# A change to a kernel

A Trainium2 kernel in raw Bass. Each change is traced through the code before it is run; then its result is given, and at the end why.

## The inputs

From the reference program:

~~~python
kernel_name = 'mk_gnn_preln_d2_gnn_r32_714f70'
~~~

The reference program's inputs, by name, type and shape:

~~~text
x: float32 [3125, 128]
src: int32 [53125]
dst: int32 [53125]
L0_gnn_W_in: float32 [128, 128]
L0_gnn_b_in: float32 [128]
L0_gnn_W1: float32 [128, 256]
L0_gnn_b1: float32 [256]
L0_gnn_W2: float32 [256, 128]
L0_gnn_b2: float32 [128]
L0_gnn_clearance: float32 [1]
L1_gnn_W1: float32 [128, 128]
L1_gnn_b1: float32 [128]
L1_gnn_W2: float32 [128, 128]
L1_gnn_b2: float32 [128]
~~~

## The kernel

This version passes the check below. Parts that the changes do not touch are left out, as marked.

~~~python
from contextlib import ExitStack
import concourse.bass as bass
from concourse import mybir
F32 = mybir.dt.float32
F16 = mybir.dt.float16
I32 = mybir.dt.int32
BF16 = mybir.dt.bfloat16
ALU = mybir.AluOpType
ACT = mybir.ActivationFunctionType
AX = mybir.AxisListType
NODES = 3125
P = 128
FULL = NODES // P
LAST = NODES - FULL * P
TILES = FULL + 1
SHORT = TILES - 1
STACK = 64
EDGES = 53125
FEAT = 128
HID = 256
STEPS = 12
DT = 0.5
EPS = 1e-5
GROUP_TILES = 4
GROUPS = [(0, 4), (4, 4), (8, 4), (12, 4), (16, 4), (21, 4), (20, 1)]
NG = len(GROUPS)
TAIL = NG - 1
SPANS = [(k0 * P, min(nt * P, NODES - k0 * P)) for k0, nt in GROUPS]
K_ORDER = [(k, g) for g, (k0, nt) in enumerate(GROUPS[:TAIL]) for k in range(k0, k0 + nt) if k != SHORT]
K_ORDER += [(SHORT, TAIL - 1), (GROUPS[TAIL][0], TAIL)]
K_FIRST = [e for e in K_ORDER if e[0] != SHORT] + [e for e in K_ORDER if e[0] == SHORT]
FIRST_BANK = [7, 6, 0, 1, 2, 6, 7]
HEAD = 2 * GROUP_TILES
LAST_HEAD = GROUP_TILES
WIN = 5
WINDOWS = NODES // WIN
WQ = 125
WCOLS = WINDOWS // WQ
WROW = TILES * WIN
SLOTS = 128
CHUNK = EDGES // WQ
BANK_WIN = 4
BANKS = 3
BATCH = BANKS * BANK_WIN
BATCHES = WINDOWS // BATCH
RUN = 2
EVERY = 4
TURN_AT = [2 + EVERY * g for g in range(NG)]
PROD_AT = [b + EVERY // 2 for b in TURN_AT]
LO_AT = [b + 4 for b in PROD_AT]
ENTRY_BATCHES = (LO_AT[-1] + 2) // 2 * 2
EARLY_TILES = 2
EARLY = EARLY_TILES * (BATCHES - ENTRY_BATCHES)
EARLY_PARTS = [(0, min(EARLY, FULL)), (0, max(EARLY - FULL, 0))]
PACK = 4096
LANES = 32
BLOCK = NODES // 5
HALVES = [(0, 313), (313, BLOCK - 313)]
SUB = 5
TURNS = CHUNK // SUB
OPEN = 1
SCRATCH = TILES * FEAT + 512 + 128 + 1024 + 256 + 512
SPLIT_TOP = 14
LN_SCALE = 2.0**11
ROW_BOUND = 12.0
def gnn_kernel(nc, x, src, dst, W_in, b_in, W1, b1, W2, b2, clearance, G1, gb1, G2, gb2, out):
    ctx = ExitStack()
    with ctx:
        def sb(name, shape, dt):
            return ctx.enter_context(nc.sbuf_tensor(name, shape, dt))
        def sem(name):
            return ctx.enter_context(nc.semaphore(name))
        rdeg_dram = nc.dram_tensor("rdeg_scratch", (NODES,), F32).ap()
        dinv_dram = nc.dram_tensor("dinv_scratch", (NODES,), F32).ap()
        deg_dram = nc.dram_tensor("deg_scratch", (NODES,), F32).ap()
        packed_dram = nc.dram_tensor("packed_scratch", (EDGES,), I32).ap()
        x2_dram = nc.dram_tensor("x2_scratch", (NODES, FEAT), F32).ap()
        rest_dram = nc.dram_tensor("rest_scratch", (TILES, P, NODES), F16).ap()
        adj_flat = sb("adj", [P, TILES * NODES + 1], F16)
        adj = adj_flat[:, 0:TILES * NODES].rearrange("p (k d) -> p k d", k=TILES)
        state = sb("state", [P, TILES, FEAT], F32)
        hi = sb("hi", [P, TILES, FEAT], F16)
        lo = sb("lo", [P, TILES, FEAT], F16)
# ... lines 84 to 89 left out
        ident = sb("ident", [P, P], F32)
# ... lines 91 to 93 left out
        scratch = sb("scratch", [128, SCRATCH], F32)
        at = [0]
        def col(n):
            at[0] += n
            return cols[:, at[0] - n:at[0]]
        decay = col(1)
        keep = col(1)
        now_keep = col(1)
        first_scale = col(1)
# ... lines 103 to 105 left out
        bound = col(STEPS + 1)
        pow2 = col(STEPS + 1)
        scale = col(STEPS + 1)
        unscale = col(STEPS + 1)
# ... lines 110 to 113 left out
        ln_a = col(TILES)
        ln_b = col(TILES)
# ... lines 116 to 132 left out
        ones_all = scratch[:, o + 2 * FEAT:o + 3 * FEAT]
        o += 1280
        act_out = scratch[:, o:o + 512]
        stats = scratch[:, o:o + TILES * 6].rearrange("p (k s) -> p k s", s=6)
        assert o + 512 == SCRATCH
        half = scratch[:, :].bitcast(F16)
        nl, nr = 128 * BATCH, WROW * BATCH
# ... lines 140 to 148 left out
        key_l = half[:, o:o + WINDOWS]
        key_r = half[:, o + 626:o + 626 + WINDOWS]
        o += 1252
        assert o <= SCRATCH * 2
        late = adj_flat[:, 0:(TILES - 1) * NODES].bitcast(F32).rearrange("p (r c) -> p r c", c=NODES)
        terms = STACK + 1
        halves = [late[0:terms, 8, c:c + FEAT // 2].bitcast(BF16) for c in range(1302, 1302 + 2 * FEAT, FEAT // 2)]
# ... lines 156 to 180 left out
        roomi = adj_flat[0:WQ, :].bitcast(I32)
        o = [0]
        def place(n, like=room):
            o[0] += n
            return like[:, o[0] - n:o[0]]
# ... lines 186 to 194 left out
        start_f = place(WCOLS)
        start_i = place(WCOLS, roomi)
        wfirst = place(WCOLS)
        wbase = place(WCOLS)
        junk = place(WCOLS * CHUNK).rearrange("p (g c) -> p g c", g=WCOLS)
        n = WCOLS * SLOTS
        wedge_i = place(n, roomi).rearrange("p (g e) -> p g e", g=WCOLS)
        wedge = place(n).rearrange("p (g e) -> p g e", g=WCOLS)
        tall, talli = adj_flat[:, :].bitcast(F32), adj_flat[:, :].bitcast(I32)
        edge_i = place(WINDOWS, talli)
        lane_i = place(WINDOWS, talli)
        row_i = place(WINDOWS, talli)
        ones16 = place(1, tall).bitcast(F16)
        o[0] += o[0] % 2
        steps16 = place((WIN + 1) * (WINDOWS + 1) // 2, tall).bitcast(F16)[:, 0:(WIN + 1) * WINDOWS].rearrange(
            "p (d q) -> p d q", d=WIN + 1)
        assert o[0] <= TILES * NODES // 2
        ps = ctx.enter_context(nc.psum_tensor("ps", [128, 8, 512], F32))
        ps_agg = [ps[:, 0, :], ps[:, 1, :], ps[:, 2, :]]
# ... lines 214 to 216 left out
        s_x = [sem(f"x_loaded{g}") for g in range(NG)]
# ... lines 218 to 220 left out
        s_decay = sem("clearance_loaded")
# ... lines 222 to 230 left out
        s_packed_out = sem("packed_edges_stored")
        s_chunk = sem("chunk_rows_ready")
        s_start = sem("window_starts_ready")
        s_wedges = [sem(f"window_edges_loaded{g}") for g in range(WCOLS)]
        s_keys = sem("window_edges_based")
        s_keysT = sem("window_edges_transposed")
        s_edge = sem("slot_edges_ready")
        s_bits = sem("slot_fields_ready")
        s_steps = sem("destination_steps_ready")
        s_counted = sem("destination_steps_summed")
# ... lines 241 to 249 left out
        s_var = sem("variances_ready")
        s_std = sem("deviations_ready")
# ... lines 252 to 256 left out
        s_kc = sem("window_keys_copied")
        s_tab = sem("scale_tables_ready")
# ... lines 259 to 317 left out
        def rows(t, dram, g):
            k0, nt = GROUPS[g]
            k1 = min(k0 + nt, FULL)
            pairs = [(t[:, k0:k1, :], dram[k0 * P:k1 * P, :].rearrange("(k p) f -> p k f", p=P))]
            if k0 + nt == TILES:
                pairs.append((t[0:LAST, SHORT, :], dram[FULL * P:NODES, :]))
            return pairs
        def parts(g):
            return 2 if sum(GROUPS[g]) == TILES else 1
        def tiles_of(t, g):
            k0, nt = GROUPS[g]
            return t[:, k0:k0 + nt, :].rearrange("p k f -> p (k f)")
        def window_layout(a):
            return a.rearrange("(g q d) -> q g d", g=WCOLS, q=WQ)
        @block.sync
        def _(sp):
# ... lines 334 to 346 left out
            p_v = packed_dram.rearrange("(p c) -> p c", c=CHUNK)
            sp.dma_start(p_v[0:112, :], packed[0:112, :]).then_inc(s_packed_out, 16)
            sp.dma_start(p_v[112:WQ, :], packed[112:WQ, :]).then_inc(s_packed_out, 16)
            for g in range(NG):
                for sbuf, dram in rows(state, x, g):
                    sp.dma_start(sbuf, dram).then_inc(s_x[g], 16)
            def store_norms(done):
                sp.dma_start(window_layout(rdeg_dram), rdeg[0:WQ, :].rearrange("p (g d) -> p g d", g=WCOLS)
                             ).then_inc(done, 16)
                sp.dma_start(window_layout(dinv_dram), dinv[0:WQ, :].rearrange("p (g d) -> p g d", g=WCOLS)
                             ).then_inc(done, 16)
            def load_norm_columns(done):
                with nc.allow_non_contiguous_dma("a column of one float per node"):
                    sp.dma_start(dinv_col[:, 0:FULL], dinv_dram[0:FULL * P].rearrange("(k p) -> p k", p=P)
                                 ).then_inc(done, 16)
                    sp.dma_start(dinv_col[0:LAST, SHORT:TILES],
                                 dinv_dram[FULL * P:NODES].rearrange("(k p) -> p k", p=LAST)).then_inc(done, 16)
# ... lines 364 to 370 left out
            with sp.If(missed != 0):
                sp.wait_ge(s_last[2], 1)
                sp.dma_start(e_raw.bitcast(I32), dst.rearrange("(p c) -> p c", c=CHUNK)).then_inc(g_in, 16)
                sp.dma_start(e_sk.bitcast(I32), src.rearrange("(p c) -> p c", c=CHUNK)).then_inc(g_in, 16)
                with sp.Fori(0, 5) as j:
                    with sp.Fori(0, TILES) as k:
# ... lines 377 to 396 left out
            for g in range(NG + 2):
                if g < NG:
                    sp.wait_ge(s_aggT, (STEPS - 1) * NG + g + 1 + OPEN)
                    for sbuf, dram in rows(xload, x, g):
                        sp.dma_start(sbuf, dram).then_inc(s_xr[g], 16)
# ... lines 402 to 419 left out
        def _(pool):
# ... lines 421 to 454 left out
            pool.wait_ge(s_terms, 1)
            pool.wait_ge(s_packed_out, 32)
            for g in range(WCOLS):
                pool.wait_ge(s_start, g + 1)
                nc.gpsimd.indirect_dma_start(
                    wedge_i[:, g, :], None, packed_dram.rearrange("(n o) -> n o", o=1),
                    bass.IndirectOffsetOnAxis(ap=start_i[:, g:g + 1], axis=0)).then_inc(s_wedges[g], 16)
            pool.wait_ge(s_ln, 1)
            for g, (k0, nt) in enumerate(GROUPS):
                for k in range(k0, k0 + nt):
                    last = nc.gpsimd.tensor_scalar(state[:, k, :], state[:, k, :], ln_a[:, k:k + 1], ln_b[:, k:k + 1],
                                                   ALU.mult, ALU.add)
                last.then_inc(s_y, 1)
            pool.wait_ge(s_flag, 1)
            missed = pool.value_load(flag[0:1, 0:1], min_val=0, max_val=1)
# ... lines 470 to 473 left out
                def stream_rest(turn, g):
                    c0, n = SPANS[g]
                    with pool.Fori(0, TILES) as k:
                        pool.wait_ge(s_restu, (turn * NG + g) * TILES + k + OPEN)
                        pool.dma_start(rest_tile[:, 0:n],
                                       rest_dram[bass.ds(k, 1), :, c0:c0 + n].rearrange("k p d -> p (k d)")
                                       ).then_inc(s_rest[g], 16)
# ... lines 481 to 484 left out
        def _(pe):
# ... lines 486 to 489 left out
                nc.tensor.matmul(ps[0:WQ, g, 0:CHUNK + 2], here[:, g * WQ:(g + 1) * WQ], chunk_d, start=True, stop=True
                                 ).then_inc(s_chunk, 1)
            pe.wait_ge(s_ident, 2)
            for g in range(WCOLS):
                pe.wait_ge(s_keys, g + 1)
                nc.tensor.transpose(ps[:, g, 0:WQ], wedge[:, g, :], ident[0:WQ, 0:WQ]).then_inc(s_keysT, 1)
            pe.wait_ge(s_steps, 1)
            for g in range(WCOLS):
                for d in range(WIN + 1):
                    mm = nc.tensor.matmul(ps[0:WQ, 6, g * (WIN + 1) + d:g * (WIN + 1) + d + 1],
                                          steps16[:, d, g * WQ:(g + 1) * WQ], ones16[:, 0:1], start=True, stop=True)
            mm.then_inc(s_counted, 1)
            def degree_total():
                pe.wait_ge(s_deg, 1)
                nc.tensor.matmul(ps[0:1, 6, 64:65], deg_sum[0:WQ, :], ones_col[0:WQ, :], start=True, stop=True
                                 ).then_inc(s_degsum, 1)
            def entry_transpose(g):
                k0, nt = GROUPS[g]
                pe.wait_ge(s_y, g + 1)
                if g == 0:
                    pe.wait_ge(s_flag, 1)
                else:
                    pe.wait_ge(s_yTc, g)
                for i in range(nt):
                    mm = nc.tensor.transpose(ps[:, 6, i * P:(i + 1) * P], state[:, k0 + i, :], ident[:, :])
                mm.then_inc(s_yT, 1)
            def entry_product(g, part):
                k0, nt = GROUPS[g]
                if part == 1:
                    for i in range(nt // 2, nt):
                        mm = nc.tensor.matmul(ps[:, 7, i * FEAT:(i + 1) * FEAT], yT[g % 2][:, i, :], w_in[:, :],
                                              start=False, stop=(i == nt - 1))
                    mm.then_inc(s_e, 1)
                    return
                pe.wait_ge(s_b_in, 64)
# ... lines 525 to 531 left out
                for i in range(nt // 2):
                    nc.tensor.matmul(ps[:, 7, i * FEAT:(i + 1) * FEAT], yT[g % 2][:, i, :], w_in[:, :],
                                     start=False, stop=False)
            def window(buf, w, bank, place):
                b, i_ = w // RUN, w % RUN
                target = bank[:, 0:BANK_WIN * WROW].rearrange("p (k c) -> p k c", k=TILES)
                return nc.tensor.matmul(target[:, :, place * WIN:(place + 1) * WIN], Lb[buf][:, b, :, i_],
                                        Rb[buf][:, b, :, i_].rearrange("p (k d) -> p k d", d=WIN),
                                        start=True, stop=True)
            def multiply(u, i):
                pe.wait_ge(s_lr[u], i + 1)
                pe.wait_ge(s_ev[u], i + OPEN)
                for w in range(BATCH):
                    mm = window(u, w, ps[:, 3 * u + w // BANK_WIN, :], w % BANK_WIN)
                mm.then_inc(s_mm[u], 1)
            for b in range(ENTRY_BATCHES):
                multiply(b % 2, b // 2)
                if b == 1:
                    degree_total()
                if b in TURN_AT:
                    entry_transpose(TURN_AT.index(b))
# ... lines 553 to 556 left out
            def first_sums(g, part):
                c0, n = SPANS[g]
                for at in range(*part):
                    k = K_FIRST[at][0]
                    for values in (hi, lo):
                        if values is hi or k != SHORT:
                            mm = nc.tensor.matmul(ps[:, FIRST_BANK[g], 0:n], values[:, k, :], adj[:, k, c0:c0 + n],
                                                  start=(at == 0 and values is hi), stop=(k == SHORT))
                return mm
# ... lines 566 to 574 left out
            with pe.If(missed != 0):
                pe.wait_ge(s_last[2], 1)
                pe.wait_ge(g_conv, 1)
                def tile_sum(j, number, left):
# ... lines 579 to 582 left out
                    with pe.Fori(0, TURNS) as c:
                        pe.wait_ge(g_ready, first + c + 1)
                        for s in range(SUB):
                            for b, (c0, n) in enumerate(HALVES):
                                mm = nc.tensor.matmul(ps[:, b, 0:n], left(s), gR[:, s, c0:c0 + n],
                                                      start=False, stop=False)
                        mm.then_inc(g_done, 1)
                    for b, (c0, n) in enumerate(HALVES):
                        mm = nc.tensor.matmul(ps[:, b, 0:n], g_zero, c625[:, c0:c0 + n], start=False, stop=True)
                    mm.then_inc(g_tile, 1)
                with pe.Fori(0, 5) as j:
                    with pe.Fori(0, TILES) as k:
# ... lines 595 to 603 left out
            def add_rest(turn, g, bank, r):
                n = SPANS[g][1]
                pe.wait_ge(s_rest[g], (turn * TILES + r + 1) * 16)
                nc.tensor.matmul(bank, hi[:, bass.ds(r, 1), :].rearrange("p k f -> p (k f)"), rest_tile[:, 0:n],
                                 start=False, stop=False)
                nc.tensor.matmul(bank, lo[:, bass.ds(r, 1), :].rearrange("p k f -> p (k f)"), rest_tile[:, 0:n],
                                 start=False, stop=False).then_inc(s_restu, 1)
# ... lines 611 to 614 left out
                def product(values, k, is_first, is_last):
                    return nc.tensor.matmul(bank, values[:, k, :], adj[:, k, c0:c0 + n], start=is_first, stop=is_last)
# ... lines 617 to 641 left out
            def hidden(t, g):
                n = SPANS[g][1]
                pe.wait_ge(s_aggT, t * NG + g + 1 + OPEN)
                pe.wait_ge(s_gelu, t * 2 * NG + (2 * g if g < TAIL else 0) + OPEN)
                for h in range(2):
                    nc.tensor.matmul(ps_hid_tail[h] if g == TAIL else ps_hid[h][:, 0:n], w1[:, h * FEAT:(h + 1) * FEAT],
                                     agg[g == TAIL][:, 0:n], start=True, stop=True).then_inc(s_hid, 1)
            def outputs(t, g):
                nt = GROUPS[g][1]
                pe.wait_ge(s_gelu, t * 2 * NG + 2 * g + 2 + OPEN)
                pe.wait_ge(s_tanh, t * NG + (g if g < TAIL else 0) + OPEN)
                for i in range(nt):
                    for h in range(2):
                        mm = nc.tensor.matmul(ps_out[g == TAIL][:, i * FEAT:(i + 1) * FEAT],
                                              hid[g == TAIL][:, h, i * P:(i + 1) * P], w2[:, h, :],
                                              start=(h == 0), stop=(h == 1))
                mm.then_inc(s_out, 1)
# ... lines 659 to 706 left out
            for layer in range(2):
                def product(g):
                    nt = GROUPS[g][1]
                    pe.wait_ge(c_aggT[layer], g + 1)
                    if 0 < g < TAIL:
                        pe.wait_ge(c_use[layer], g)
                    for i in range(nt):
                        mm = nc.tensor.matmul(ps_out[g == TAIL][:, i * FEAT:(i + 1) * FEAT],
                                              agg[g == TAIL][:, i * P:(i + 1) * P], wg[:, layer, :],
                                              start=True, stop=True)
                    mm.then_inc(c_out[layer], 1)
                if layer == 0:
                    pe.wait_ge(s_diag, 2)
                    for part in ((0, LAST_HEAD, 12), (1, 0, 12), (0, 12, 20), (1, 12, 20)):
                        edge_sums(STEPS, part[0], (c_hi[0], c_lo[0]), 0, part[1:])
                for g in range(NG):
# ... lines 723 to 730 left out
                    if layer == 0 and g == 3:
                        pe.wait_ge(s_sq, 1)
                        nc.tensor.matmul(ps[:, 7, 0:1], ones_all, top[:, 0:1], start=True, stop=True).then_inc(s_sqT, 1)
                product(TAIL)
        @block.scalar
        def _(act):
            def split_hi(group, state_count, factor):
                act.wait_ge(s_upd, state_count)
                nc.scalar.activation(tiles_of(hi, group), tiles_of(state, group), ACT.Copy, scale=factor
                                     ).then_inc(s_hi, 1)
            for done in (*s_ev, s_gelu, s_tanh):
                act.sem_inc(done, OPEN)
            with nc.allow_non_contiguous_dma("one float on every partition"):
                act.dma_start(decay, clearance.rearrange("(a f) -> a f", a=1).broadcast_to((128, 1))).then_inc(s_decay, 16)
            act.dma_start(w_in[:, :], W_in).then_inc(s_b_in, 16)
            act.wait_ge(s_b_room, 1)
            for p in (0, 32, 64):
                act.dma_start(bias[p:p + 1, 0, :], b_in.rearrange("(a f) -> a f", a=1)).then_inc(s_b_in, 16)
            act.wait_ge(s_packed_out, 32)
            act.dma_start(w1[:, :], W1).then_inc(s_w, 16)
            act.dma_start(w2[:, :, :], W2.rearrange("(h p) f -> p h f", p=FEAT)).then_inc(s_w, 16)
            act.dma_start(wg[:, 0, :], G1).then_inc(s_w, 16)
# ... lines 753 to 757 left out
                act.dma_start(b1c[:, :], b1.rearrange("(h p) -> p h", p=FEAT)).then_inc(s_w, 16)
            def slot_edges(g):
                act.wait_ge(s_keysT, g + 1)
                nc.scalar.activation(edge_i[:, g * WQ:(g + 1) * WQ], ps[:, g, 0:WQ], ACT.Relu).then_inc(s_edge, 1)
            def slot_keys(g):
                act.wait_ge(s_bits, g + 1)
                q = slice(g * WQ, (g + 1) * WQ)
                nc.scalar.activation(key_l[:, q], row_i[:, q], ACT.Copy)
                nc.scalar.activation(key_r[:, q], lane_i[:, q], ACT.Copy).then_inc(s_kc, 1)
            slot_edges(0)
            for g in range(1, WCOLS):
                slot_edges(g)
                slot_keys(g - 1)
            slot_keys(WCOLS - 1)
            act.wait_ge(s_var, 1)
            nc.scalar.activation(ln_a[:, :], ln_b[:, :], ACT.Sqrt).then_inc(s_std, 1)
            def entry_copy(g):
                nt = GROUPS[g][1]
                act.wait_ge(s_yT, g + 1)
                if g >= 2:
                    act.wait_ge(s_e, g - 1)
                nc.scalar.activation(yT[g % 2][:, 0:nt, :], ps[:, 6, 0:nt * P].rearrange("p (k f) -> p k f", f=P),
                                     ACT.Relu).then_inc(s_yTc, 1)
            def entry_tanh(g):
                act.wait_ge(s_e, g + 1)
                nc.scalar.activation(tiles_of(state, g), ps[:, 7, 0:GROUPS[g][1] * FEAT], ACT.Tanh).then_inc(s_upd, 1)
            def evict(u, i):
                act.wait_ge(s_mm[u], i + 1 + OPEN)
                nc.scalar.activation(
                    adj[:, :, bass.ds((i * 2 + u) * BATCH * WIN, BATCH * WIN)].rearrange(
                        "p k (b c) -> p b k c", b=BANKS),
                    ps[:, 3 * u:3 * u + 3, 0:BANK_WIN * WROW].rearrange(
                        "p b (k c) -> p b k c", k=TILES), ACT.Copy).then_inc(s_ev[u], 1)
            for b in range(ENTRY_BATCHES):
                evict(b % 2, b // 2)
                if b == 2:
                    act.wait_ge(s_deg1, 1)
                    nc.scalar.activation(root[0:WQ, :], root[0:WQ, :], ACT.Sqrt).then_inc(s_sqrt, 1)
                if b in TURN_AT:
                    entry_copy(TURN_AT.index(b))
# ... lines 798 to 804 left out
            nc.scalar.activation(
                adj[:, :, NODES - WIN:NODES],
                ps[:, 0, 0:BANK_WIN * WROW].rearrange("p (k c) -> p k c", k=TILES)[:, :, 0:WIN],
                ACT.Copy).then_inc(s_last[2], 1)
            act.wait_ge(s_last[2], 1)
            act.dma_start(adj[STACK:P, SHORT, :], adj[0:STACK, SHORT, :]).then_inc(s_pair, 16)
            def gelu(t, g):
                n = SPANS[g][1]
                act.wait_ge(s_out, t * NG + (g if g < TAIL else 0) + OPEN)
                for h in range(2):
                    act.wait_ge(s_hid, t * 2 * NG + 2 * g + (2 if g == TAIL else h + 1) + OPEN)
                    nc.scalar.activation(hid[g == TAIL][:, h, 0:n],
                                         ps_hid_tail[h] if g == TAIL else ps_hid[h][:, 0:n], ACT.Gelu,
                                         bias=b1c[:, h:h + 1], scale=now_unscale
                                         ).then_inc(s_gelu, 1)
            def tanh(t, g):
                n = GROUPS[g][1] * FEAT
                act.wait_ge(s_bias, t * NG + g + 1)
                act.wait_ge(s_upd, (t + 1) * NG + g)
                nc.scalar.activation(act_out[:, 0:n], ps_out[g == TAIL][:, 0:n], ACT.Tanh
                                     ).then_inc(s_tanh, 1)
            def next_hi(t, g):
                split_hi(g, (t + 1) * NG + g + 1, next_scale[:, :])
            def step(t, last):
                def norm_hi(g):
                    act.wait_ge(s_t, g + 1)
                    nc.scalar.activation(tiles_of(hi, g), tiles_of(state, g), ACT.Relu).then_inc(c_hi[0], 1)
                act.wait_ge(s_now, t + 1)
                for g in range(1, TAIL):
# ... lines 834 to 890 left out
        def _(dve):
            chain = [0]
            def link(ins):
                chain[0] += 1
                ins.then_inc(s_v, 1)
                dve.wait_ge(s_v, chain[0])
            V = nc.vector
# ... lines 898 to 916 left out
                                     ALU.add, ALU.max))
                V.tensor_scalar(start_i[:, g:g + 1], start_f[:, g:g + 1], float(EDGES - SLOTS), None, ALU.min
                                ).then_inc(s_start, 1)
            dve.wait_ge(s_decay, 16)
            link(V.tensor_scalar(keep, decay, 0.0, -DT, ALU.max, ALU.mult))
            link(V.tensor_scalar(keep, keep, 1.0, None, ALU.add))
            V.tensor_scalar(now_keep, keep, 1 / DT, None, ALU.mult)
            link(V.scalar_tensor_tensor(out=decay, in0=keep, scalar=-1.0, in1=keep, op0=ALU.mult, op1=ALU.max))
            V.memset(bound[:, 0:1], 2.0)
            link(V.memset(pow2, 1.0 / (2 * DT)))
            link(V.tensor_tensor_scan(bound[:, 1:STEPS + 1], decay.broadcast_to((128, STEPS)), pow2[:, 1:STEPS + 1], 2.0,
                                      ALU.mult, ALU.add))
            def power_of_two(dst_, inverse, src_):
                link(V.tensor_scalar(dst_.bitcast(I32), src_.bitcast(I32), 0x7F800000, None, ALU.bitwise_and))
                link(V.tensor_scalar(inverse.bitcast(I32), dst_.bitcast(I32), -1.0, float(254 << 23),
                                     ALU.mult, ALU.add))
            power_of_two(pow2, scale, bound)
            link(V.tensor_scalar(scale, scale, 2.0**SPLIT_TOP, None, ALU.mult))
            V.tensor_scalar(first_scale, scale[:, 0:1], 1 / DT, None, ALU.mult)
            V.tensor_scalar(unscale, pow2, 2.0**-SPLIT_TOP * DT, None, ALU.mult).then_inc(s_tab, 1)
            mv = mean_var[:, :].rearrange("p (k s) -> p k s", s=2)
            def row_statistics(g):
                k0, nt = GROUPS[g]
                for k in range(k0, k0 + nt):
                    last_ = V.bn_stats(stats[:, k, :], state[:, k, :])
                return last_
            def variances():
                for k in range(TILES):
                    last_ = V.bn_aggr(mv[:, k, :], stats[:, k, :])
                link(last_)
                return V.tensor_scalar(ln_b[:, :], mv[:, :, 1], EPS, None, ALU.add)
            def key_group(g):
                dve.wait_ge(s_wedges[g], 16)
                V.tensor_scalar(wedge[:, g, :], wedge_i[:, g, :], wbase[:, g:g + 1], float(LANES * 1023), ALU.subtract,
                                ALU.min).then_inc(s_keys, 1)
            def key_fields(g):
                dve.wait_ge(s_edge, g + 1)
                q = slice(g * WQ, (g + 1) * WQ)
                V.tensor_scalar(row_i[:, q], edge_i[:, q], P - 1, None, ALU.bitwise_and)
                V.tensor_scalar(lane_i[:, q], edge_i[:, q], 7, None, ALU.arith_shift_right).then_inc(s_bits, 1)
            for g in range(NG):
                dve.wait_ge(s_x[g], 16 * parts(g))
                last = row_statistics(g)
                if g >= 2:
                    key_fields(g - 2)
                if 1 <= g <= WCOLS:
                    key_group(g - 1)
            link(last)
            variances().then_inc(s_var, 1)
            def degree_steps():
                dve.wait_ge(s_kc, WCOLS)
                for d in range(WIN + 1):
                    last_ = V.tensor_scalar(steps16[:, d, :], key_r, float(LANES * d + 1), None, ALU.is_ge)
                last_.then_inc(s_steps, 1)
            def degrees():
                dve.wait_ge(s_counted, 1)
                sums = ps[0:WQ, 6, 0:WCOLS * (WIN + 1)].rearrange("p (g d) -> p g d", d=WIN + 1)
                link(V.tensor_copy(root[0:WQ, :].rearrange("p (g d) -> p g d", d=WIN), sums[:, :, 1:WIN + 1]))
                link(V.tensor_tensor(deg[0:WQ, :].rearrange("p (g d) -> p g d", d=WIN), sums[:, :, 0:WIN],
                                     root[0:WQ, :].rearrange("p (g d) -> p g d", d=WIN), ALU.subtract))
                V.tensor_reduce(deg_sum[0:WQ, :], deg[0:WQ, :], AX.X, ALU.add).then_inc(s_deg, 1)
                V.tensor_scalar(root[0:WQ, :], deg[0:WQ, :], 1.0, None, ALU.add).then_inc(s_deg1, 1)
                link(V.tensor_scalar(rdeg[0:WQ, :], deg[0:WQ, :], 1.0, None, ALU.max))
                link(V.reciprocal(rdeg[0:WQ, :], rdeg[0:WQ, :]))
            def norm_factors():
                dve.wait_ge(s_std, 1)
                link(V.reciprocal(ln_a[:, :], ln_a[:, :]))
                V.scalar_tensor_tensor(out=ln_b[:, :], in0=mv[:, :, 0], scalar=-1.0, in1=ln_a[:, :], op0=ALU.mult,
                                       op1=ALU.mult).then_inc(s_ln, 1)
            def lo_of(group, values, factor):
                k0, nt = GROUPS[group]
                k1 = min(k0 + nt, FULL)
                op = ALU.max if factor is None else ALU.mult
                if k1 < k0 + nt:
                    V.scalar_tensor_tensor(out=hi[STACK:P, SHORT, :], in0=values[0:STACK, SHORT, :],
                                           scalar=0.0 if factor is None else factor[0:STACK, :],
                                           in1=hi[0:STACK, SHORT, :], op0=op, op1=ALU.subtract)
                return V.scalar_tensor_tensor(out=lo[:, k0:k1, :], in0=values[:, k0:k1, :],
                                              scalar=0.0 if factor is None else factor,
                                              in1=hi[:, k0:k1, :], op0=op, op1=ALU.subtract)
            def split_lo(group, hi_count, factor):
                dve.wait_ge(s_hi, hi_count)
                lo_of(group, state, factor).then_inc(s_lo, 1)
            def bias_of(row_, nt):
                return bias[:, row_:row_ + 1, :].broadcast_to((P, nt, FEAT))
            def one_hots(u, first_window, nw):
                b, w = max(nw // RUN, 1), min(nw, RUN)
                for buf, keys, counts in ((Lb[u], key_l, count_l), (Rb[u], key_r, count_r)):
                    m = buf.shape[2]
                    k_ = keys[:, bass.ds(first_window, nw)].rearrange("p (b o w) -> p b o w", o=1, w=w)
                    c_ = counts[:, :, 0:w].rearrange("p (o i) w -> p o i w", o=1)
                    last_ = V.tensor_tensor(buf[:, 0:b, :, 0:w], c_.broadcast_to((128, b, m, w)),
                                            k_.broadcast_to((128, b, m, w)), ALU.is_equal)
                return last_
            def batch(u, i):
                dve.wait_ge(s_mm[u], i + OPEN)
                one_hots(u, (i * 2 + u) * BATCH, BATCH).then_inc(s_lr[u], 1)
            dve.wait_ge(s_counts, 1)
            for b in range(ENTRY_BATCHES):
                dve.wait_ge(s_kc, min(b * BATCH + BATCH - 1, WINDOWS - 1) // WQ + 1)
                batch(b % 2, b // 2)
                if b == 0:
                    norm_factors()
                    degree_steps()
                if b == 1:
                    degrees()
                if b == 3:
                    dve.wait_ge(s_sqrt, 1)
                    V.reciprocal(dinv[0:WQ, :], root[0:WQ, :]).then_inc(s_norms, 1)
                if b == 2:
                    dve.wait_ge(s_degsum, 1)
                    link(V.tensor_copy(total[0:1, :], ps[0:1, 6, 64:65]))
                    V.tensor_scalar(flag[0:1, 0:1], total[0:1, :], float(EDGES), None, ALU.not_equal).then_inc(s_flag, 1)
                if b in LO_AT:
                    split_lo(LO_AT.index(b), LO_AT.index(b) + 1, first_scale)
# ... lines 1032 to 1034 left out
            dve.wait_ge(s_mm[0], BATCHES // 2 + OPEN)
            one_hots(0, WINDOWS - 1, 1).then_inc(s_last[0], 1)
            missed = dve.value_load(flag[0:1, 0:1], min_val=0, max_val=1)
            with dve.If(missed != 0):
# ... lines 1039 to 1048 left out
                def turns(j, number, with_left):
                    first_turn = (j * (TILES + 1) + number) * TURNS
                    with dve.Fori(0, TURNS) as c:
                        dve.wait_ge(g_conv, j * per_block + number + 2)
                        dve.wait_ge(g_done, first_turn + c + OPEN)
                        for s in range(SUB):
                            at_ = bass.ds(c * SUB + s, 1)
                            if with_left:
                                V.tensor_scalar(gL[:, s, :], c625[:, 0:128], e_sk[:, at_], None, ALU.is_equal)
                            last_ = V.tensor_scalar(gR[:, s, :], c625, e_dst[:, at_], None, ALU.is_equal)
                        last_.then_inc(g_ready, 1)
                    dve.wait_ge(g_tile, j * (TILES + 1) + number + 1)
                per_block = TILES + 2
                with dve.Fori(0, 5) as j:
                    V.tensor_copy(e_sk, e_src).then_inc(g_conv, 1)
                    with dve.Fori(0, TILES) as k:
                        turns(j, k, True)
                        dve.wait_ge(g_store, (j * TILES + k + OPEN) * 16)
                        for b, (c0, n_) in enumerate(HALVES):
                            last = V.tensor_copy(g_rest[:, c0:c0 + n_], ps[:, b, 0:n_])
                        last.then_inc(g_restk, 1)
                        dve.wait_ge(g_restk, j * TILES + k + 1)
                        for b, (c0, n_) in enumerate(HALVES):
# ... lines 1072 to 1084 left out
                def then(ins):
                    number[0] += 1
                    ins.then_inc(g_chain, 1)
                    dve.wait_ge(g_chain, number[0])
# ... lines 1089 to 1106 left out
            def means(t, g, first=False):
                c0, n_ = SPANS[g]
                dve.wait_ge(s_agg, t * NG + g + 1)
                dve.wait_ge(s_hid, t * 2 * NG + (2 * g if g < TAIL else 0) + OPEN)
                source = ps[:, FIRST_BANK[g], :] if first else ps_agg[2 if g == TAIL else g % 2]
                V.tensor_tensor(agg[g == TAIL][:, 0:n_], source[:, 0:n_],
                                row[:, c0:c0 + n_], ALU.mult).then_inc(s_aggT, 1)
            def add_bias(t, g):
                nt = GROUPS[g][1]
                dve.wait_ge(s_out, t * NG + g + 1 + OPEN)
                p_ = ps_out[g == TAIL][:, 0:nt * FEAT].rearrange("p (k f) -> p k f", f=FEAT)
                V.tensor_tensor(p_, p_, bias_of(1, nt), ALU.add).then_inc(s_bias, 1)
            def update(t, g):
                n_ = GROUPS[g][1] * FEAT
                dve.wait_ge(s_tanh, t * NG + g + 1 + OPEN)
                V.scalar_tensor_tensor(out=tiles_of(state, g), in0=tiles_of(state, g), scalar=now_keep,
                                       in1=act_out[:, 0:n_], op0=ALU.mult, op1=ALU.add).then_inc(s_upd, 1)
            def next_lo(t, g):
                split_lo(g, (t + 1) * NG + g + 1, next_scale[:, :])
            def step_scales(t):
                dve.wait_ge(s_hi, (t + 1) * NG)
                dve.wait_ge(s_lo, (t + 1) * NG)
                V.tensor_scalar(now_unscale, unscale[:, bass.ds(t, 1)], 1.0, None, ALU.mult)
                V.tensor_scalar(next_scale, scale[:, bass.ds(t + 1, 1)], 1.0, None, ALU.mult).then_inc(s_now, 1)
# ... lines 1131 to 1157 left out
            def add_loops(g):
                k0, nt = GROUPS[g]
                k1 = min(k0 + nt, FULL)
                diag = adj_flat[:, k0 * span:k1 * span].rearrange("p (k r) -> p k r", r=span)[:, :, 0:P]
                last_ = V.tensor_tensor(diag, diag, ident[:, :].rearrange("p (o d) -> p o d", o=1).broadcast_to((P, k1 - k0, P)),
                                        ALU.add)
                if k1 < k0 + nt:
                    for p0 in (0, STACK):
                        corner = adj_flat[p0:p0 + LAST, FULL * span:FULL * span + LAST]
                        last_ = V.tensor_tensor(corner, corner, ident[p0:p0 + LAST, p0:p0 + LAST], ALU.add)
                last_.then_inc(s_diag, 1)
# ... lines 1169 to 1200 left out
            def norm_rows(g):
                k0, nt = GROUPS[g]
                dve.wait_ge(s_fac, 1 if g < 3 else 2 if g < 5 else 3)
                dve.wait_ge(s_x2o[g], 16 * parts(g))
                for k in range(k0, k0 + nt):
                    last_ = V.tensor_scalar(state[:, k, :], state[:, k, :], ln_a[:, k:k + 1], ln_b[:, k:k + 1],
                                            ALU.mult, ALU.add)
                last_.then_inc(s_t, 1)
            def norm_lo(g):
                dve.wait_ge(s_t, g + 1)
                dve.wait_ge(c_hi[0], g + 1)
                lo_of(g, state, None).then_inc(c_lo[0], 1)
# ... lines 1213 to 1283 left out
                def scaled(g):
                    c0, n_ = SPANS[g]
                    dve.wait_ge(c_agg[layer], g + 1)
                    if layer == 0:
                        dve.wait_ge(s_dinv[g], 16)
                    if 0 < g < TAIL:
                        dve.wait_ge(c_out[layer], g)
                    V.tensor_tensor(agg[g == TAIL][:, 0:n_], ps_agg[2 if g == TAIL else g % 2][:, 0:n_],
                                    row[:, c0:c0 + n_], ALU.mult).then_inc(c_aggT[layer], 1)
# ... lines 1293 to 1314 left out
                def next_layer_lo(g):
                    dve.wait_ge(c_hi[1], g + 1)
                    lo_of(g, state, top[:, 2:3]).then_inc(c_lo[1], 1)
# ... lines 1318 to 1350 left out
_INS = ["x", "src", "dst", "L0_gnn_W_in", "L0_gnn_b_in", "L0_gnn_W1", "L0_gnn_b1", "L0_gnn_W2", "L0_gnn_b2",
        "L0_gnn_clearance", "L1_gnn_W1", "L1_gnn_b1", "L1_gnn_W2", "L1_gnn_b2"]
_OUTS = [((NODES, FEAT), "float32")]
def kernel(**inputs):
# ... lines 1355 to 1360 left out
    for name in _INS:
        a = _np.ascontiguousarray(inputs[name])
        arrays[f"in_{name}_dram"] = a
        args.append(nc.dram_tensor(f"in_{name}_dram", a.shape, _mybir.dt.from_np(a.dtype), kind="ExternalInput").ap())
    for i, (shape, dtype) in enumerate(_OUTS):
        dt = _mybir.dt.from_np(_np.dtype(dtype))
        args.append(nc.dram_tensor(f"out_{i}_dram", shape, dt, kind="ExternalOutput").ap())
# ... lines 1368 to 1372 left out
~~~

## The check

Each version is built for the chip and then run in the instruction-level simulator with its race detector on. The run must end, and the outputs must be finite and agree with the reference within bounds. A version can fail by a data race, a semaphore race, a deadlock, NaN or inf, wrong values, a read of memory that it has not written, or a refusal by the build. The simulator fills memory that was never written with NaN and refuses most reads of bytes that still belong to an earlier tile.

## Change 1, to the kernel above

~~~diff
--- before.py
+++ after.py
@@ -44,9 +44,11 @@
 BATCH = BANKS * BANK_WIN
 BATCHES = WINDOWS // BATCH
 RUN = 2
-EVERY = 4
-TURN_AT = [2 + EVERY * g for g in range(NG)]
-PROD_AT = [b + EVERY // 2 for b in TURN_AT]
+EVERY = 3
+TURN_AT = [10 + EVERY * g for g in range(NG)]
+PROD_AT = [b + 2 for b in TURN_AT]
+STEPS_AT, COUNT_AT, TOTAL_AT, DINV_AT = 6, 8, 10, 12
+VAR_AT, FACTORS_AT = 7, 8
 LO_AT = [b + 4 for b in PROD_AT]
 ENTRY_BATCHES = (LO_AT[-1] + 2) // 2 * 2
 EARLY_TILES = 2
@@ -347,6 +349,7 @@
             p_v = packed_dram.rearrange("(p c) -> p c", c=CHUNK)
             sp.dma_start(p_v[0:112, :], packed[0:112, :]).then_inc(s_packed_out, 16)
             sp.dma_start(p_v[112:WQ, :], packed[112:WQ, :]).then_inc(s_packed_out, 16)
+            sp.wait_ge(s_wedges[0], 16)
             for g in range(NG):
                 for sbuf, dram in rows(state, x, g):
                     sp.dma_start(sbuf, dram).then_inc(s_x[g], 16)
@@ -490,15 +493,19 @@
                 nc.tensor.matmul(ps[0:WQ, g, 0:CHUNK + 2], here[:, g * WQ:(g + 1) * WQ], chunk_d, start=True, stop=True
                                  ).then_inc(s_chunk, 1)
             pe.wait_ge(s_ident, 2)
-            for g in range(WCOLS):
+            def key_transpose(g):
                 pe.wait_ge(s_keys, g + 1)
-                nc.tensor.transpose(ps[:, g, 0:WQ], wedge[:, g, :], ident[0:WQ, 0:WQ]).then_inc(s_keysT, 1)
-            pe.wait_ge(s_steps, 1)
-            for g in range(WCOLS):
-                for d in range(WIN + 1):
-                    mm = nc.tensor.matmul(ps[0:WQ, 6, g * (WIN + 1) + d:g * (WIN + 1) + d + 1],
-                                          steps16[:, d, g * WQ:(g + 1) * WQ], ones16[:, 0:1], start=True, stop=True)
-            mm.then_inc(s_counted, 1)
+                if g >= 1:
+                    pe.wait_ge(s_edge, g)
+                nc.tensor.transpose(ps[:, 7, 0:WQ], wedge[:, g, :], ident[0:WQ, 0:WQ]).then_inc(s_keysT, 1)
+            def count_steps():
+                pe.wait_ge(s_steps, 1)
+                for g in range(WCOLS):
+                    for d in range(WIN + 1):
+                        mm = nc.tensor.matmul(ps[0:WQ, 6, g * (WIN + 1) + d:g * (WIN + 1) + d + 1],
+                                              steps16[:, d, g * WQ:(g + 1) * WQ], ones16[:, 0:1], start=True, stop=True)
+                mm.then_inc(s_counted, 1)
+            key_transpose(0)
             def degree_total():
                 pe.wait_ge(s_deg, 1)
                 nc.tensor.matmul(ps[0:1, 6, 64:65], deg_sum[0:WQ, :], ones_col[0:WQ, :], start=True, stop=True
@@ -546,7 +553,11 @@
                 mm.then_inc(s_mm[u], 1)
             for b in range(ENTRY_BATCHES):
                 multiply(b % 2, b // 2)
-                if b == 1:
+                if b < WCOLS - 1:
+                    key_transpose(b + 1)
+                if b == STEPS_AT:
+                    count_steps()
+                if b == COUNT_AT:
                     degree_total()
                 if b in TURN_AT:
                     entry_transpose(TURN_AT.index(b))
@@ -746,7 +757,7 @@
             act.wait_ge(s_b_room, 1)
             for p in (0, 32, 64):
                 act.dma_start(bias[p:p + 1, 0, :], b_in.rearrange("(a f) -> a f", a=1)).then_inc(s_b_in, 16)
-            act.wait_ge(s_packed_out, 32)
+            act.wait_ge(s_wedges[0], 16)
             act.dma_start(w1[:, :], W1).then_inc(s_w, 16)
             act.dma_start(w2[:, :, :], W2.rearrange("(h p) f -> p h f", p=FEAT)).then_inc(s_w, 16)
             act.dma_start(wg[:, 0, :], G1).then_inc(s_w, 16)
@@ -758,19 +769,14 @@
                 act.dma_start(b1c[:, :], b1.rearrange("(h p) -> p h", p=FEAT)).then_inc(s_w, 16)
             def slot_edges(g):
                 act.wait_ge(s_keysT, g + 1)
-                nc.scalar.activation(edge_i[:, g * WQ:(g + 1) * WQ], ps[:, g, 0:WQ], ACT.Relu).then_inc(s_edge, 1)
+                nc.scalar.activation(edge_i[:, g * WQ:(g + 1) * WQ], ps[:, 7, 0:WQ], ACT.Relu).then_inc(s_edge, 1)
             def slot_keys(g):
                 act.wait_ge(s_bits, g + 1)
                 q = slice(g * WQ, (g + 1) * WQ)
                 nc.scalar.activation(key_l[:, q], row_i[:, q], ACT.Copy)
                 nc.scalar.activation(key_r[:, q], lane_i[:, q], ACT.Copy).then_inc(s_kc, 1)
             slot_edges(0)
-            for g in range(1, WCOLS):
-                slot_edges(g)
-                slot_keys(g - 1)
-            slot_keys(WCOLS - 1)
-            act.wait_ge(s_var, 1)
-            nc.scalar.activation(ln_a[:, :], ln_b[:, :], ACT.Sqrt).then_inc(s_std, 1)
+            slot_keys(0)
             def entry_copy(g):
                 nt = GROUPS[g][1]
                 act.wait_ge(s_yT, g + 1)
@@ -790,7 +796,14 @@
                         "p b (k c) -> p b k c", k=TILES), ACT.Copy).then_inc(s_ev[u], 1)
             for b in range(ENTRY_BATCHES):
                 evict(b % 2, b // 2)
-                if b == 2:
+                if b < WCOLS - 1:
+                    slot_edges(b + 1)
+                if 1 <= b < WCOLS:
+                    slot_keys(b)
+                if b == VAR_AT:
+                    act.wait_ge(s_var, 1)
+                    nc.scalar.activation(ln_a[:, :], ln_b[:, :], ACT.Sqrt).then_inc(s_std, 1)
+                if b == COUNT_AT + 1:
                     act.wait_ge(s_deg1, 1)
                     nc.scalar.activation(root[0:WQ, :], root[0:WQ, :], ACT.Sqrt).then_inc(s_sqrt, 1)
                 if b in TURN_AT:
@@ -917,23 +930,24 @@
                                      ALU.add, ALU.max))
                 V.tensor_scalar(start_i[:, g:g + 1], start_f[:, g:g + 1], float(EDGES - SLOTS), None, ALU.min
                                 ).then_inc(s_start, 1)
-            dve.wait_ge(s_decay, 16)
-            link(V.tensor_scalar(keep, decay, 0.0, -DT, ALU.max, ALU.mult))
-            link(V.tensor_scalar(keep, keep, 1.0, None, ALU.add))
-            V.tensor_scalar(now_keep, keep, 1 / DT, None, ALU.mult)
-            link(V.scalar_tensor_tensor(out=decay, in0=keep, scalar=-1.0, in1=keep, op0=ALU.mult, op1=ALU.max))
-            V.memset(bound[:, 0:1], 2.0)
-            link(V.memset(pow2, 1.0 / (2 * DT)))
-            link(V.tensor_tensor_scan(bound[:, 1:STEPS + 1], decay.broadcast_to((128, STEPS)), pow2[:, 1:STEPS + 1], 2.0,
-                                      ALU.mult, ALU.add))
             def power_of_two(dst_, inverse, src_):
                 link(V.tensor_scalar(dst_.bitcast(I32), src_.bitcast(I32), 0x7F800000, None, ALU.bitwise_and))
                 link(V.tensor_scalar(inverse.bitcast(I32), dst_.bitcast(I32), -1.0, float(254 << 23),
                                      ALU.mult, ALU.add))
-            power_of_two(pow2, scale, bound)
-            link(V.tensor_scalar(scale, scale, 2.0**SPLIT_TOP, None, ALU.mult))
-            V.tensor_scalar(first_scale, scale[:, 0:1], 1 / DT, None, ALU.mult)
-            V.tensor_scalar(unscale, pow2, 2.0**-SPLIT_TOP * DT, None, ALU.mult).then_inc(s_tab, 1)
+            def scale_tables():
+                dve.wait_ge(s_decay, 16)
+                link(V.tensor_scalar(keep, decay, 0.0, -DT, ALU.max, ALU.mult))
+                link(V.tensor_scalar(keep, keep, 1.0, None, ALU.add))
+                V.tensor_scalar(now_keep, keep, 1 / DT, None, ALU.mult)
+                link(V.scalar_tensor_tensor(out=decay, in0=keep, scalar=-1.0, in1=keep, op0=ALU.mult, op1=ALU.max))
+                V.memset(bound[:, 0:1], 2.0)
+                link(V.memset(pow2, 1.0 / (2 * DT)))
+                link(V.tensor_tensor_scan(bound[:, 1:STEPS + 1], decay.broadcast_to((128, STEPS)),
+                                          pow2[:, 1:STEPS + 1], 2.0, ALU.mult, ALU.add))
+                power_of_two(pow2, scale, bound)
+                link(V.tensor_scalar(scale, scale, 2.0**SPLIT_TOP, None, ALU.mult))
+                V.tensor_scalar(first_scale, scale[:, 0:1], 1 / DT, None, ALU.mult)
+                V.tensor_scalar(unscale, pow2, 2.0**-SPLIT_TOP * DT, None, ALU.mult).then_inc(s_tab, 1)
             mv = mean_var[:, :].rearrange("p (k s) -> p k s", s=2)
             def row_statistics(g):
                 k0, nt = GROUPS[g]
@@ -954,15 +968,7 @@
                 q = slice(g * WQ, (g + 1) * WQ)
                 V.tensor_scalar(row_i[:, q], edge_i[:, q], P - 1, None, ALU.bitwise_and)
                 V.tensor_scalar(lane_i[:, q], edge_i[:, q], 7, None, ALU.arith_shift_right).then_inc(s_bits, 1)
-            for g in range(NG):
-                dve.wait_ge(s_x[g], 16 * parts(g))
-                last = row_statistics(g)
-                if g >= 2:
-                    key_fields(g - 2)
-                if 1 <= g <= WCOLS:
-                    key_group(g - 1)
-            link(last)
-            variances().then_inc(s_var, 1)
+            key_group(0)
             def degree_steps():
                 dve.wait_ge(s_kc, WCOLS)
                 for d in range(WIN + 1):
@@ -1011,19 +1017,32 @@
             def batch(u, i):
                 dve.wait_ge(s_mm[u], i + OPEN)
                 one_hots(u, (i * 2 + u) * BATCH, BATCH).then_inc(s_lr[u], 1)
+            scale_tables()
+            key_fields(0)
             dve.wait_ge(s_counts, 1)
             for b in range(ENTRY_BATCHES):
                 dve.wait_ge(s_kc, min(b * BATCH + BATCH - 1, WINDOWS - 1) // WQ + 1)
                 batch(b % 2, b // 2)
-                if b == 0:
+                if b < WCOLS - 1:
+                    key_group(b + 1)
+                if 1 <= b < WCOLS:
+                    key_fields(b)
+                if b < NG:
+                    dve.wait_ge(s_x[b], 16 * parts(b))
+                    last = row_statistics(b)
+                if b == VAR_AT - 1:
+                    link(last)
+                    variances().then_inc(s_var, 1)
+                if b == STEPS_AT:
+                    degree_steps()
+                if b == FACTORS_AT:
                     norm_factors()
-                    degree_steps()
-                if b == 1:
+                if b == COUNT_AT:
                     degrees()
-                if b == 3:
+                if b == DINV_AT:
                     dve.wait_ge(s_sqrt, 1)
                     V.reciprocal(dinv[0:WQ, :], root[0:WQ, :]).then_inc(s_norms, 1)
-                if b == 2:
+                if b == TOTAL_AT:
                     dve.wait_ge(s_degsum, 1)
                     link(V.tensor_copy(total[0:1, :], ps[0:1, 6, 64:65]))
                     V.tensor_scalar(flag[0:1, 0:1], total[0:1, :], float(EDGES), None, ALU.not_equal).then_inc(s_flag, 1)
~~~

### Trace

1. The hunks in order.
 - Constants: `EVERY` 4 to 3; `TURN_AT` 10,13,…,28; `PROD_AT` 12,…,30; `LO_AT` 16,…,34; `ENTRY_BATCHES` 36 (was 34); new `*_AT` batch numbers.
 - SP: the `x` loads into `state` now wait for `s_wedges[0]`.
 - PE: the key transposes become `key_transpose(g)`, all into PSUM bank 7; `count_steps()` (bank 6, reads `steps16`) becomes a function; only `key_transpose(0)` stays before the batches.
 - PE loop: `key_transpose(b+1)` for b<4, `count_steps` at 6, `degree_total` at 8.
 - ACT: weight loads wait on `s_wedges[0]`; `slot_edges` reads bank 7; slots 1 to 4, the variance Sqrt and the degree Sqrt move into the loop after `evict`.
 - DVE: `scale_tables()` becomes a function; `key_group`, `key_fields`, `row_statistics`, `variances`, `degree_steps`, `norm_factors`, `degrees` move into the batch loop.

2. Schedule numbers. WINDOWS 625, WCOLS 5, BATCH 12, BATCHES 52. `EARLY` = 2*(52-36) = 32, so the parts are (0,24) and (0,8), legal ranges. Batch b needs `s_kc` ≥ (12b+11)//125+1: b=0 needs 1, b=10 needs 2 (131//125+1), b=35 needs 4 (431//125+1). `slot_keys(4)` comes at ACT b=4, so the keys arrive early enough.

3. Does the new loop block? At b=0 DVE runs `batch(0)`, `key_group(1)`, `row_statistics(0)`. PE runs `multiply(0)`, `key_transpose(1)`, whose `pe.wait_ge(s_edge, 1)` is met by `slot_edges(0)` before the ACT loop. ACT runs `evict(0)`, then `slot_edges(1)`. At b=1 DVE `key_fields(1)` waits `s_edge` ≥ 2, given there. At b=6 `degree_steps` waits `s_kc` ≥ 5, from ACT b=4; PE `count_steps` follows `multiply(6)`. At b=7 ACT waits `s_var` from DVE b=6; DVE b=8 waits `s_std` and `s_counted`, PE b=8 `s_deg`, ACT b=9 `s_deg1`, DVE b=10 `s_degsum`, PE b=10 `s_flag` and `s_y`. Each producer precedes its consumer, so no cycle appears in the printed lines.

4. PSUM bank 7: does a key transpose meet a reader? `pe.wait_ge(s_edge, g)` holds transpose g until read g-1 ended; transposes end at b=3 and products start at b=12. `multiply` uses banks 3u to 3u+2, so 0 to 5. Bank 6 has counts at 6, the total at 8 (column 64, after `s_deg`), turns from 10 behind `s_flag`. These lines close it.

5. Scratch: does `stats` meet `Lb`/`Rb` now that statistics run between one-hots? `stats` lies at float 5120, half 10240 to 10540. The keys end within 11264 and are 1252 halves long, so they cannot start after 10540. The version before wrote keys while `stats` was live, so keys must end by 10240. If the left-out `Lb`/`Rb` lines use the same rising `o` before the keys, those buffers are lower. That ordering is in lines left out, so nothing is rested on it.

6. Where do the key buffers live? `roomi = adj_flat[0:WQ, :].bitcast(I32)` and `tall, talli = adj_flat[:, :].bitcast(F32), ...`. So `wedge_i`, `wedge` (640 floats each), `edge_i`, `lane_i`, `row_i` (625 each), `ones16` and `steps16` (6*626/2 = 1878 floats) are all placed inside `adj_flat`, ending by `TILES * NODES // 2`. `evict` writes `adj[:, :, bass.ds((i * 2 + u) * BATCH * WIN, BATCH * WIN)]`: 60 columns in each of 25 rows of 3125 halves. Before the change, PE ran the counts before `multiply(0)`, so `s_steps` and the five `s_kc` preceded every eviction. That wait is now moved to b=6. Can an eviction overlap live key data?

7. Arithmetic for `steps16`. It spans 6*625 = 3750 halves in one run, longer than the 3125 row pitch. Whatever its start, it contains every column residue. So batch 5's columns 300 to 359 of some tile lie within it, and so do batch 0's columns 0 to 59. All 128 partitions are used by both.

8. Order between `degree_steps` and `evict(5)`. DVE at b=6: `batch(0, 3)` waits `s_mm[0]` ≥ 4, that is multiplies 0, 2 and 4. Next are `s_x[6]` and `s_kc` ≥ 5; the fifth `s_kc` is given at ACT b=4, before `evict(5)`. `s_lr[1]` from DVE b=5 only allows `multiply(5)`, and `evict(5)` waits for `s_mm[1]`. No wait on DVE covers `evict(5)`, and no wait on ACT covers `degree_steps`. Two engines write the same `adj` bytes unordered. The reverse side too: PE `count_steps` reads `steps16` after `multiply(6)`, while `evict(6)` may write columns 360 to 419 as soon as `s_mm[0]` rises.

9. Earlier collision. `wedge_i` to `row_i` are 3155 consecutive floats, apart from nothing placed between, about two row pitches; columns 0 to 59 of at least one tile fall in it. `evict(0)` writes them while groups 1 to 4 are still being loaded by Pool's indirect DMA, based by DVE, or split into rows and lanes. DVE at b=0 needs no eviction before `key_group(1)`. Which buffer is hit depends on earlier placements left out, so step 8 is the firmer ground.

10. Values also suffer: `steps16` written after `evict(0)` leaves 0/1 comparison results in adjacency columns 0 to 59 of some tile, and nothing printed evicts them again. The 16-bit `adj` values would be finite but wrong.

11. Remaining places. `scale_tables` still waits `s_decay`, and `first_scale` precedes `split_lo` at b=16. Delayed DMA waits in SP and ACT hang on `s_wedges[0]`, which Pool raises from `s_start`; no cycle is printed.

12. Weighing. Wrong adjacency is certain by the end, but the unordered overlap of `evict` with the buffers in `adj_flat` comes sooner, in the first batches and surely by batch 6, and holds for any placement. The forecast is a data race.

Verdict before the run: it fails with a data race (chance of passing: 4 in 100).

### Result

The version failed with a data race.

~~~text
RaceCondition: Single-core race (core 0)
WRITE(adj) without proper synchronization with prior op WRITE(adj) that updates window_edges_loaded4 to 16, but this WRITE only waited on window_edges_loaded4 >= 0. The prior op is SDMA packets on SWDGE queue 0 (qPoolDynamic) engines 4,5,6,7,8 (#4 on engine 0).
Prior Instruction I-271 :  PL DMACopy out=[dt.int32@adj_set+6241:[[39063, 125], [1, 128]]] in=[dt.int32@packed_scratch_set:[[1, 53125], [1, 1]], dt.int32@adj_set+3593:[[39063, 125], [1, 1]], R[Pool_last_index_269]] queue=qPoolDynamic mode=Copy oob_is_err=True cce_op=AluOpType.bypass single_packet=False ant_dge_precooked=False  update:S[window_edges_loaded4]+=16
Current Instruction I-4785 : ACT Activation wait:S[windows_multiplied0]>=2 out=[dt.float16@adj_set:[[78126, 128], [20, 3], [3125, 25], [1, 20]]] in=[dt.float32@ps_set:[[4096, 128], [512, 3], [1, 500]], 0, 1, 0] func=ActivationFunctionType.Copy  update:S[windows_stored0]++1
~~~

## Trying a fix

Steps 6 and 9 found it. `evict(0)` on ACT, `I-4785`, writes columns 0 to 59 of every `adj` row. Pool's fifth gather, `I-271`, writes int32 6241 to 6368, halves 12482 to 12737, crossing row 4's start at 12500; ACT never waits for `window_edges_loaded4`. Live buffers need columns not yet evicted.

~~~diff
--- before.py
+++ after.py
@@ -201,14 +201,15 @@
         junk = place(WCOLS * CHUNK).rearrange("p (g c) -> p g c", g=WCOLS)
         n = WCOLS * SLOTS
+        o[0] = (4 * NODES + 420) // 2
         wedge_i = place(n, roomi).rearrange("p (g e) -> p g e", g=WCOLS)
         wedge = place(n).rearrange("p (g e) -> p g e", g=WCOLS)
         tall, talli = adj_flat[:, :].bitcast(F32), adj_flat[:, :].bitcast(I32)
+        o[0] = (5 * NODES + 420) // 2
         edge_i = place(WINDOWS, talli)
         lane_i = place(WINDOWS, talli)
+        o[0] = (6 * NODES + 420) // 2
         row_i = place(WINDOWS, talli)
         ones16 = place(1, tall).bitcast(F16)
-        o[0] += o[0] % 2
-        steps16 = place((WIN + 1) * (WINDOWS + 1) // 2, tall).bitcast(F16)[:, 0:(WIN + 1) * WINDOWS].rearrange(
-            "p (d q) -> p d q", d=WIN + 1)
+        steps16 = [adj[:, 3 + d // 2, 720 + d % 2 * WINDOWS:720 + (d % 2 + 1) * WINDOWS] for d in range(WIN + 1)]
         assert o[0] <= TILES * NODES // 2
         ps = ctx.enter_context(nc.psum_tensor("ps", [128, 8, 512], F32))
@@ -504,5 +505,5 @@
                     for d in range(WIN + 1):
                         mm = nc.tensor.matmul(ps[0:WQ, 6, g * (WIN + 1) + d:g * (WIN + 1) + d + 1],
-                                              steps16[:, d, g * WQ:(g + 1) * WQ], ones16[:, 0:1], start=True, stop=True)
+                                              steps16[d][:, g * WQ:(g + 1) * WQ], ones16[:, 0:1], start=True, stop=True)
                 mm.then_inc(s_counted, 1)
             key_transpose(0)
@@ -973,5 +974,5 @@
                 dve.wait_ge(s_kc, WCOLS)
                 for d in range(WIN + 1):
-                    last_ = V.tensor_scalar(steps16[:, d, :], key_r, float(LANES * d + 1), None, ALU.is_ge)
+                    last_ = V.tensor_scalar(steps16[d], key_r, float(LANES * d + 1), None, ALU.is_ge)
                 last_.then_inc(s_steps, 1)
             def degrees():
~~~

Key buffers now start at column 419 or later in rows 4 to 6; key work ends before `evict(5)`. `steps16` takes columns 720 to 1969 of rows 3 to 5, written after all five `s_kc` and read before `multiply(7)`. Later evictions replace its leftovers. The total stays below the old one. Left-out aliases, such as `late` buffers or `stats` against `Lb`, could still hide a second fault, so passing is likelier than not, without certainty. Chance of passing: 66 in 100.

The patched version passed the check.

The run confirms that the new places keep both the order and the values, though not on a chip. The patch cures the fault: later evictions write over the key buffers only when those are dead. No wait is added and no overlap given up. It also moves `lane_i` and `steps16`, which shared columns with early evictions too; no run tested those moves alone. The left-out aliases that the forecast feared caused no failure.

## Why change 1 failed

The rule is the checker's, from the message: two writes of the same bytes need an order. In the passing kernel above, all five transposes and `pe.wait_ge(s_steps, 1)` came before the first multiply, so every evict was ordered behind the loads.

A chip would be harmed too. The code orders nothing there: a load landing first loses the shared slots before `key_group(4)` reads them, and one landing last overwrites adjacency. Not run.

The trace in hindsight. The forecast was right. Step 6 decided it, by seeing the key buffers inside `adj_flat` and the moved wait. Step 9 then named the reported pair, the first evict against the loads of the later groups. It left open which buffer is hit, since earlier placements are not printed; the message settles it as `wedge_i` group 4, in tile 4.

Step 8's pair, `degree_steps` against `evict(5)`, recounts correctly but was not the one reported. In the patched version `steps16` lies in columns 720 to 1969 of tiles 3 to 5, so that race is gone, and the wrong adjacency of step 10 with it: the evictions of those columns come later and write over the comparison results. Step 5 left the `Lb`/`Rb` positions to lines not printed, and rested nothing on them.

Step 1 is false in part: the degree Sqrt on ACT and `norm_factors`, `degree_steps` and `degrees` on DVE were already in the batch loop, at batches 2, 0, 0 and 1, and only moved to later batches. No later step rests on that.

To carry over. When a setup phase is moved into a loop, take every buffer that aliases the loop's output and check that each write of the loop to that buffer's bytes is still ordered behind the buffer's last write and last read, and which removed wait had kept it there.
